# A change to a kernel

A Trainium2 kernel in raw Bass. Each change is traced through the code before it is run; then its result is given, and at the end why.

## The inputs

From the reference program:

~~~python
kernel_name = 'mk_vit_tower_d2_tok_img512_r4_66d335'
~~~

The reference program's inputs, by name, type and shape:

~~~text
x: float32 [8, 32, 32, 29]
L0_tok_W: float32 [29, 128]
L0_attn_Wq: float32 [128, 128]
L0_attn_bq: float32 [128]
L0_attn_Wk: float32 [128, 128]
L0_attn_bk: float32 [128]
L0_attn_Wv: float32 [128, 128]
L0_attn_bv: float32 [128]
L0_attn_Wo: float32 [128, 128]
L0_attn_bo: float32 [128]
L0_attn_gamma: float32 [128]
L0_attn_beta: float32 [128]
L0_ffn_attn_w: float32 [128, 1]
L0_ffn_attn_b: float32 [1]
L0_ffn_gate_w: float32 [128, 8]
L0_ffn_gate_b: float32 [8]
L0_ffn_w1: float32 [8, 128, 512]
L0_ffn_b1: float32 [8, 512]
L0_ffn_w2: float32 [8, 512, 128]
L0_ffn_b2: float32 [8, 128]
L1_attn_W_qkv: float32 [128, 384]
L1_attn_b_qkv: float32 [384]
L1_attn_W_proj: float32 [128, 128]
L1_attn_b_proj: float32 [128]
L1_ffn_Wr: float32 [128, 8]
L1_ffn_W1: float32 [8, 128, 512]
L1_ffn_b1: float32 [8, 512]
L1_ffn_W2: float32 [8, 512, 128]
L1_ffn_b2: float32 [8, 128]
~~~

## The kernel

This version passes the check below. Parts that the changes do not touch are left out, as marked.

~~~python
from contextlib import ExitStack
import concourse.bass as bass
from concourse import mybir
F32 = mybir.dt.float32
F32R = mybir.dt.float32r
BF16 = mybir.dt.bfloat16
I32 = mybir.dt.int32
U32 = mybir.dt.uint32
ALU = mybir.AluOpType
ACT = mybir.ActivationFunctionType
AX = mybir.AxisListType.X
P = 128
# ... lines 13 to 103 left out
class Shared:
# ... lines 105 to 108 left out
        self.nc, self.B, self.T, self.K, self.E, self.D = nc, B, T, K, E, D
# ... lines 110 to 231 left out
    def logits(self, dve, i, ps, freed):
        nc, n = self.nc, self.size(i)
        dve.wait_ge(self.gate_ps, i * 3 + 3)
        nc.vector.tensor_tensor(self.lg[0:n, 0, :], ps[0:n, 0:self.E], self.gate_b[0:n, :], ALU.add).then_inc(freed, 1)
        dve.drain()
        nc.vector.tensor_reduce(self.nmx[0:n, :], self.lg[0:n, 0, :], AX, ALU.max, negate=True).then_inc(self.top_done, 1)
# ... lines 238 to 332 left out
def embed_and_attend(nc, H, ident, half, mean1, rstd1, score1, experts, shared, gate, chosen, ins, B, S, D, NH):
# ... lines 334 to 337 left out
    CPB = S // CH
# ... lines 339 to 357 left out
    GATES = {1: "biased", 2: "shift", 5: "sums", 6: "weights", 9: 0, 11: 1, 13: 2, 15: 3, 17: 4, 19: 5, 21: "pooled", 22: "logits", 27: "ranks",
# ... lines 359 to 369 left out
    with ExitStack() as ctx:
# ... lines 371 to 582 left out
        def _(pe):
# ... lines 584 to 663 left out
            def batch(b, par, prior, more):
                uses = psA_uses(b, prior)
                for m in range(BURSTS):
# ... lines 667 to 683 left out
                    if not more and GATES.get(m) in ("weights", "pooled", "logits"):
# ... lines 685 to 708 left out
        def _(dve):
# ... lines 710 to 835 left out
            def make_gates(part):
# ... lines 837 to 846 left out
                elif part == "logits":
                    shared.logits(dve, 0, psA, psA_free)
# ... lines 849 to 1057 left out
class Rest:
# ... lines 1059 to 1080 left out
    def dve(self, dve, m, n):
# ... lines 1082 to 1117 left out
        elif (m, n) == (10, 0):
            s.logits(dve, 1, self.ps, self.freed)
# ... lines 1120 to 1127 left out
    CPB = S // CH
# ... lines 1129 to 1192 left out
def block_attention(nc, H, queue, counts, row, idx, sent, tile_e, tile_row, parts, w1, w1_in, ident, half, ins, B, S, D):
# ... lines 1194 to 1198 left out
    CPB = S // CH
# ... lines 1200 to 1207 left out
    with ExitStack() as ctx:
# ... lines 1209 to 1217 left out
        before, all_ones = c.sb("before", [P, P]), c.sb("all_ones", [P, P])
# ... lines 1219 to 1227 left out
        same, left, pos, both = (c.sb(n, [P, T, E]) for n in ("same", "left", "pos", "both"))
# ... lines 1229 to 1245 left out
        (w_in, cleared, ready, var_x, root_x, var_z, root_z, f_done, x_ps, hi_done, x_done, xt_done, qk_ps, qk_done, v_ps, v_done, s_ps,
         sub_done, exp_done, diag_done, o_ps, o_done, p_ps, h_done, zn_done, z_ps, z_done, l_ps, gap_done, ex_done, row_done, sel_done,
         pos_ps, slot_done, tab_in, n_ps, n_done, planned, padded) = (c.sem(n) for n in (
            "w_in cleared ready var_x root_x var_z root_z f_done x_ps hi_done x_done xt_done qk_ps qk_done v_ps v_done s_ps "
            "sub_done exp_done diag_done o_ps o_done p_ps h_done zn_done z_ps z_done l_ps gap_done ex_done row_done sel_done "
            "pos_ps slot_done tab_in n_ps n_done planned padded").split())
# ... lines 1252 to 1273 left out
        def _(pool):
# ... lines 1275 to 1277 left out
            def send(n, lo, hi):
                pool.wait_ge(slot_done, n + 1)
                pool.wait_ge(row_done, n + 1)
                for i in range(lo, hi):
                    k, t = divmod(i, T)
                    pool.indirect_dma_start(queue, bass.IndirectOffsetOnAxis(ap=idx[n % NROW][:, k, t:t + 1], axis=0),
                                            row[n % NROW][:, k, t, :], None).then_inc(sent[n % NROW], 16)
            nc.gpsimd.memset(diag[:, :, :], 0.0)
            nc.gpsimd.memset(all_ones[:, :], 1.0)
            nc.gpsimd.memset(counts[:, :], 0.0)
            pool.drain()
            pool.sem_inc(cleared, 1)
            root(norm_x, var_x, root_x, 0)
            root(norm_x, var_x, root_x, 1)
            for b in range(B):
                if b >= 2:
                    send(b - 2, 0, 3)
                if b + 2 < B:
                    root(norm_x, var_x, root_x, b + 2)
                if b >= 2:
                    send(b - 2, 3, 12)
                root(norm_z, var_z, root_z, b)
                if b >= 2:
                    send(b - 2, 12, 2 * T)
            send(B - 2, 0, 2 * T)
            send(B - 1, 0, 2 * T)
            for p in range(NROW):
                pool.wait_ge(sent[p], len(range(p, B, NROW)) * 16 * K * T)
        @block.scalar
        def _(act):
            def first_bits(n, ch):
                nc.scalar.activation(x_hi[:, ch * CH:(ch + 1) * CH], xT[:, ch * CH:(ch + 1) * CH], ACT.Copy).then_inc(hi_done, 1)
            def places(n, ch):
                act.wait_ge(x_ps, n * CPB + (ch + 1))
                nc.scalar.activation(xT[:, :].rearrange("d (s i) -> d i s", i=SB)[:, ch * SB // 2:(ch + 1) * SB // 2, :],
                                     psX[ch][:, :].rearrange("d (i s) -> d i s", s=SB), ACT.Copy).then_inc(xt_done, 1)
            def copy_z(n, ch):
                if n and ch == 0:
                    act.wait_ge(l_ps, n)
                act.wait_ge(z_ps, n * CPB + (ch + 1))
                nc.scalar.activation(zT[:, ch * CH:(ch + 1) * CH], psQ[ch][:, :], ACT.Copy).then_inc(z_done, 1)
            def copy_rows(n):
                act.wait_ge(zn_done, n + 1)
                nc.scalar.activation(row[n % NROW][:, 1, :, 0:D], row[n % NROW][:, 0, :, 0:D], ACT.Copy).then_inc(row_done, 1)
            def queries_keys(n, ch):
                if n and ch == 0:
                    act.wait_ge(s_ps, n)
                for i in range(2):
                    act.wait_ge(qk_ps, n * 4 + (2 * ch + i + 1))
                    nc.scalar.activation(qk[i][:, ch * CH:(ch + 1) * CH], psQ[i][:, :], ACT.Identity, bias=bcol[:, i:i + 1]).then_inc(qk_done, 1)
            def values(n):
                for h in range(2):
                    act.wait_ge(v_ps, n * 2 + (h + 1))
                    nc.scalar.activation(v[:, h * TPC:(h + 1) * TPC, :], psX[h][:, :].rearrange("p (i d) -> p i d", d=D), ACT.Copy).then_inc(v_done, 1)
            def attended(b):
                tokens = oT[:, :].rearrange("d (i s) -> d s i", s=SB)
                if b:
                    act.wait_ge(p_ps, b * 2)
                for h in range(2):
                    act.wait_ge(o_ps, b * 2 + (h + 1))
                    nc.scalar.activation(tokens[:, h * SB // 2:(h + 1) * SB // 2, :], psO[h][:, :].rearrange("d (s i) -> d s i", i=SB),
                                         ACT.Identity, bias=bcol[:, 2:3]).then_inc(o_done, 1)
            def route_exp(n):
                act.wait_ge(gap_done, n + 1)
                nc.scalar.activation(ex[:, :], gap[:, :], ACT.Exp).then_inc(ex_done, 1)
            act.wait_ge(w_in, W_IN)
            for ch in range(CPB):
                places(0, ch)
            act.drain()
            for ch in range(CPB):
                first_bits(0, ch)
            for ch in range(CPB):
                queries_keys(0, ch)
            values(0)
            for b in range(B):
                if b + 1 < B:
                    places(b + 1, 0)
                act.wait_ge(sub_done, b + 1)
                nc.scalar.activation(pr[:, :, :], sc[:, :, :], ACT.Exp, scale=SCALE).then_inc(exp_done, 1)
                if b + 1 < B:
                    places(b + 1, 1)
                    act.drain()
                    for ch in range(CPB):
                        first_bits(b + 1, ch)
# ... lines 1362 to 1376 stand in the diff
            route_exp(B - 1)
        @block.tensor
        def _(pe):
            def turn(n):
                pe.wait_ge(f_done, n + 1)
                for ch in range(CPB):
                    if n:
                        pe.wait_ge(v_done, (n - 1) * 2 + (ch + 1))
                    for i in range(TPC):
                        last = nc.tensor.transpose(psX[ch][:, i * P:(i + 1) * P], f[n % 2][:, ch * TPC + i, :], ident[:, :])
                    last.then_inc(x_ps, 1)
            def turn_z(n):
                pe.wait_ge(zn_done, n + 1)
                for ch in range(CPB):
                    for i in range(TPC):
                        last = nc.tensor.transpose(psQ[ch][:, i * P:(i + 1) * P], row[n % NROW][:, 0, ch * TPC + i, 0:D], ident[:, :])
# ... lines 1393 to 1398 stand in the diff
                        pe.wait_ge(qk_done, n * 4 + (i + 1))
                    product(nc, psQ[i][:, :], w_hi[:, i, :], w_lo[:, i, :], x_hi[:, cols], x_lo[:, cols]).then_inc(qk_ps, 1)
            def place(src, s):
                return src[:, s * SB:(s + 1) * SB]
            def values(n):
                pe.wait_ge(xt_done, n * CPB + CPB)
                for g in range(G):
                    last = nc.tensor.matmul(psX[g // TPC][:, g % TPC * D:(g % TPC + 1) * D], xT[:, g * P:(g + 1) * P], w_v[:, :], start=True, stop=True)
                    if g % TPC == TPC - 1:
                        last.then_inc(v_ps, 1)
            def scores(n):
                pe.wait_ge(qk_done, n * 4 + 4)
                if n:
                    pe.wait_ge(sub_done, n)
                for g in range(G):
                    for a in range(SG):
                        last = nc.tensor.matmul(psS[a * SB:(a + 1) * SB, g * SB:(g + 1) * SB], place(qk[0], g * SG + a), place(qk[1], g * SG + a),
                                                start=True, stop=True)
                last.then_inc(s_ps, 1)
            def attend(b):
                pe.wait_ge(diag_done, b + 1)
                pe.wait_ge(v_done, b * 2 + 2)
                for h in range(2):
                    if b:
                        pe.wait_ge(h_done, (b - 1) * 2 + (h + 1))
                    for i in range(TPC):
                        g = h * TPC + i
                        last = nc.tensor.matmul(psO[h][:, i * P:(i + 1) * P], v[:, g, :], diag[:, g, :], start=True, stop=True)
                    last.then_inc(o_ps, 1)
            def output(b):
                pe.wait_ge(o_done, b * 2 + 2)
                for h in range(2):
                    nc.tensor.matmul(psO[h][:, :], ones_r[:, :], b_lo[:, :], start=True, stop=False)
                    nc.tensor.matmul(psO[h][:, :], ones_r[:, :], b_hi[:, :], start=False, stop=False)
                    for i in range(TPC):
                        t = h * TPC + i
                        last = nc.tensor.matmul(psO[h][:, i * P:(i + 1) * P], oT[:, t * P:(t + 1) * P], w_proj[:, :], start=False, stop=(i == TPC - 1))
                    last.then_inc(p_ps, 1)
            def logits(n):
                pe.wait_ge(z_done, (n + 1) * CPB)
                if n:
                    pe.wait_ge(sel_done, n)
                for t in range(T):
                    last = nc.tensor.matmul(psR[:, t * E:(t + 1) * E], zT[:, t * P:(t + 1) * P], w_r[:, :], start=True, stop=True)
                last.then_inc(l_ps, 1)
            def positions(n):
                pe.wait_ge(sel_done, n + 1)
                if n:
                    pe.wait_ge(slot_done, n)
                nc.tensor.matmul(psR[:, TE:2 * TE], before[:, :], both[:, :, :], start=True, stop=False)
                nc.tensor.matmul(psR[:, TE:2 * TE], all_ones[:, :], counts[:, :].unsqueeze(1).broadcast_to([P, T, E]), start=False, stop=False)
                for d in range(1, T):
                    last = nc.tensor.matmul(psR[:, TE + d * E:2 * TE], all_ones[:, :], both[:, 0:T - d, :], start=False, stop=(d == T - 1))
                last.then_inc(pos_ps, 1)
            pe.wait_ge(ready, 1)
            pe.wait_ge(cleared, 1)
            turn(0)
            for ch in range(CPB):
                project(0, ch)
            values(0)
            scores(0)
            for b in range(B):
                if b + 1 < B:
# ... lines 1462 to 1478 stand in the diff
            pe.wait_ge(slot_done, B)
            nc.tensor.matmul(psS[:, 0:E], all_ones[:, :], counts[:, :], start=True, stop=True).then_inc(n_ps, 1)
        @block.vector
        def _(dve):
            def tile(n, i):
                return H[:, bass.ds(n * T + i, 1), :]
            def moments_of(n, norm, var):
                stat, mv, veps, _ = norm
                moments(nc, dve, lambda i: tile(n, i), stat, mv, veps, var, T)
            def apply_x(n):
                dve.wait_ge(root_x, n + 1)
                standardise(nc, lambda i: tile(n, i), lambda i: f[n % 2][:, i:i + 1, :], norm_x[1], norm_x[3], T).then_inc(f_done, 1)
            def apply_z(n):
                dve.wait_ge(root_z, n + 1)
                if n >= NROW:
                    dve.wait_ge(sent[n % NROW], n // NROW * (16 * K * T))
                standardise(nc, lambda i: tile(n, i), lambda i: row[n % NROW][:, 0, i:i + 1, 0:D], norm_z[1], norm_z[3], T).then_inc(zn_done, 1)
            def split_x(n):
                for ch in range(CPB):
                    cols = slice(ch * CH, (ch + 1) * CH)
                    dve.wait_ge(hi_done, n * CPB + (ch + 1))
                    nc.vector.tensor_tensor(x_lo[:, cols], xT[:, cols], x_hi[:, cols].bitcast(F32), ALU.subtract).then_inc(x_done, 1)
            def shift(b):
                s = psS[:, 0:SC].rearrange("p (g j) -> p g j", j=SB)
                dve.wait_ge(s_ps, b + 1)
                nc.vector.tensor_reduce(mx[:, :], s, AX, ALU.max)
                dve.drain()
                nc.vector.tensor_tensor(sc[:, :, :], s, mx[:, :].unsqueeze(2).broadcast_to([P, G, SB]), ALU.subtract).then_inc(sub_done, 1)
            def weights(b):
                dve.wait_ge(exp_done, b + 1)
                nc.vector.tensor_reduce(sm[:, :], pr[:, :, :], AX, ALU.add)
                dve.drain()
                nc.vector.reciprocal(sm[:, :], sm[:, :])
                dve.drain()
                nc.vector.tensor_tensor(pr[:, :, :], pr[:, :, :], sm[:, :].unsqueeze(2).broadcast_to([P, G, SB]), ALU.mult)
                dve.drain()
                if b:
                    dve.wait_ge(o_ps, b * 2)
                for a in range(SG):
                    rows = slice(a * SB, (a + 1) * SB)
                    last = nc.vector.transpose(diag[rows, :, rows], pr[rows, :, :])
                last.then_inc(diag_done, 1)
            def add(b):
                for h in range(2):
                    dve.wait_ge(p_ps, b * 2 + (h + 1))
                    out = H[:, bass.ds(b * T + h * TPC, TPC), :]
                    nc.vector.tensor_tensor(out, out, psO[h][:, :].rearrange("p (i d) -> p i d", d=D), ALU.add).then_inc(h_done, 1)
                dve.drain()
            def choose(n):
                whole = [P, T, E]
                order = rev[:, :, :].broadcast_to(whole)
                lg = psR[:, 0:TE].rearrange("p (t e) -> p t e", e=E)
                dve.wait_ge(l_ps, n + 1)
                for k, src in ((0, lg), (1, left[:, :, :])):
                    nc.vector.tensor_reduce(top[:, k, :], src, AX, ALU.max)
                    dve.drain()
                    nc.vector.tensor_tensor(same[:, :, :], src, top[:, k, :].unsqueeze(2).broadcast_to(whole), ALU.is_equal)
                    dve.drain()
                    nc.vector.tensor_tensor(same[:, :, :], same[:, :, :], order, ALU.mult)
                    dve.drain()
                    nc.vector.tensor_reduce(first_[:, k, :], same[:, :, :], AX, ALU.max)
                    dve.drain()
                    nc.vector.tensor_tensor(sel[:, k, :, :], order, first_[:, k, :].unsqueeze(2).broadcast_to(whole), ALU.is_equal)
                    dve.drain()
                    if k == 0:
                        nc.vector.scalar_tensor_tensor(left[:, :, :], sel[:, 0, :, :], HIDE, lg, ALU.mult, ALU.add)
                        dve.drain()
                nc.vector.tensor_tensor(both[:, :, :], sel[:, 0, :, :], sel[:, 1, :, :], ALU.add).then_inc(sel_done, 1)
                nc.vector.tensor_tensor(gap[:, :], top[:, 1, :], top[:, 0, :], ALU.subtract).then_inc(gap_done, 1)
                dve.drain()
                nc.vector.tensor_reduce(newc[:, :], both[:, :, :].rearrange("p t e -> p e t"), AX, ALU.add)
            def route(n):
                r = row[n % NROW]
                dve.wait_ge(ex_done, n + 1)
                nc.vector.tensor_scalar(den[:, :], ex[:, :], 1.0, None, ALU.add)
                dve.wait_ge(pos_ps, n + 1)
                nc.vector.tensor_tensor(pos[:, :, :], psR[:, TE:2 * TE].rearrange("p (t e) -> p t e", e=E),
                                        base[:, :, :].broadcast_to([P, T, E]), ALU.add)
                dve.drain()
                nc.vector.reciprocal(r[:, 0, :, D + 1:D + 2], den[:, :].unsqueeze(2))
                nc.vector.tensor_tensor(vals[:, :, :, :], sel[:, :, :, :], pos[:, :, :].unsqueeze(1).broadcast_to([P, K, T, E]), ALU.mult)
                dve.drain()
                nc.vector.tensor_tensor(r[:, 1, :, D + 1:D + 2], ex[:, :].unsqueeze(2), r[:, 0, :, D + 1:D + 2], ALU.mult)
                nc.vector.tensor_reduce(slot[:, :, :], vals[:, :, :, :], AX, ALU.add)
                nc.vector.tensor_copy(r[:, :, :, D:D + 1].bitcast(I32), place_of[:, :, n * T:(n + 1) * T].unsqueeze(3))
                nc.vector.tensor_tensor(counts[:, :], counts[:, :], newc[:, :], ALU.add)
                dve.drain()
                nc.vector.tensor_copy(idx[n % NROW][:, :, :], slot[:, :, :])
                dve.drain()
                dve.sem_inc(slot_done, 1)
            def plan():
                dve.wait_ge(n_ps, 1)
                nc.vector.tensor_copy(n_f[:, 0, :], psS[0:1, 0:E])
                dve.drain()
                nc.vector.tensor_copy(n_i[:, :], n_f[:, 0, :]).then_inc(n_done, 1)
                nc.vector.tensor_tensor(mark[:, :, :], n_f[:, 0, :].unsqueeze(2).broadcast_to([1, E, M]), steps[:, :, :].broadcast_to([1, E, M]), ALU.is_gt)
                dve.drain()
                nc.vector.tensor_reduce(tiles[:, 0, :], mark[:, :, :], AX, ALU.add)
                dve.drain()
                nc.vector.tensor_tensor(upto[:, :, :], upto[:, :, :], tiles[:, :, :].broadcast_to([1, E, E]), ALU.mult)
                dve.drain()
                nc.vector.tensor_reduce(ends[:, 0, :], upto[:, :, :], AX, ALU.add)
                dve.drain()
                nc.vector.tensor_tensor(over[:, :, :], ends[:, :, :].broadcast_to([1, N, E]), number[:, :].unsqueeze(2).broadcast_to([1, N, E]), ALU.is_le)
                dve.drain()
                nc.vector.tensor_reduce(e_f[:, :], over[:, :, :], AX, ALU.add)
                nc.vector.tensor_tensor(part[:, :, :], over[:, :, :], tiles[:, :, :].broadcast_to([1, N, E]), ALU.mult)
                dve.drain()
                nc.vector.tensor_reduce(done_f[:, :], part[:, :, :], AX, ALU.add)
                dve.drain()
                nc.vector.tensor_tensor(row_f[:, :], number[:, :], done_f[:, :], ALU.subtract)
                dve.drain()
                nc.vector.tensor_scalar(row_f[:, :], row_f[:, :], float(CH), None, ALU.mult)
                nc.vector.tensor_scalar(done_f[:, :], e_f[:, :], float(STRIDE), None, ALU.mult)
                dve.drain()
                nc.vector.tensor_tensor(row_f[:, :], row_f[:, :], done_f[:, :], ALU.add)
                dve.drain()
                nc.vector.tensor_scalar(row_f[:, :], row_f[:, :], float(E * STRIDE), None, ALU.min)
                nc.vector.tensor_scalar(e_f[:, :], e_f[:, :], float(E - 1), None, ALU.min)
                dve.drain()
                nc.vector.tensor_copy(tile_row[:, :], row_f[:, :])
                nc.vector.tensor_copy(tile_e[:, :], e_f[:, :])
                dve.drain()
                dve.sem_inc(planned, 1)
            moments_of(0, norm_x, var_x)
            nc.vector.memset(ones[:, :], 1.0)
            dve.drain()
            nc.vector.tensor_copy(ones_r[:, :], ones[:, :])
            dve.wait_ge(w_in, W_IN)
            split_f32r(nc, dve, b_hi[:, :], b_lo[:, :], brow[:, :])
            split_f32r(nc, dve, w_hi[:, :, :], w_lo[:, :, :], w_qk[:, :, :]).then_inc(ready, 1)
            apply_x(0)
            dve.drain()
            moments_of(1, norm_x, var_x)
            split_x(0)
            apply_x(1)
            nc.vector.memset(pad[:, :, :], 0.0)
            dve.wait_ge(tab_in, 16 * 4)
            dve.drain()
            nc.vector.tensor_copy(pad[:, :, D:D + 1].bitcast(I32), pad_place[:, :, :])
            dve.wait_ge(cleared, 1)
            for b in range(B):
                shift(b)
                if b + 2 < B:
                    moments_of(b + 2, norm_x, var_x)
# ... lines 1624 to 1638 stand in the diff
def token_experts(nc, queue, result, tile_e, tile_row, ident, parts, w, w_in, B, S, D):
    E, _, WIDE = parts.shape
    NB = (WIDE - 1) // (4 * P)
    N = tile_e.shape[1]
    NW = len(w)
    assert NB == 4
    with ExitStack() as ctx:
        c = Core(nc, ctx, "f1")
        rows = [c.sb(f"rows{i}", [P, TPC, ROW]) for i in range(2)]
        meta = [c.sb(f"meta{i}", [P, TPC, 2]) for i in range(5)]
        idx = [c.sb(f"idx{i}", [P, TPC], U32) for i in range(2)]
        out = [c.sb(f"out{i}", [P, TPC, D]) for i in range(2)]
        x_ps, t_ps, t_read, y_done, meta_done, out_ready = (c.sem(n) for n in "x_ps t_ps t_read y_done meta_done out_ready".split())
        rows_in, sent = ([c.sem(f"{n}{i}") for i in range(2)] for n in ("rows_in", "sent"))
        block = ctx.enter_context(nc.Block())
        @block.sync
        def _(sp):
            def load_rows(m):
                first = sp.value_load(tile_row[0:1, m:m + 1], min_val=0, max_val=E * (B * S + CH))
                if m >= 2:
                    sp.wait_ge(meta_done, m - 1)
                    sp.wait_ge(x_ps, m - 1)
                sp.dma_start(rows[m % 2][:, :, :], queue[bass.ds(first, CH), :].rearrange("(p i) c -> p i c", p=P)).then_inc(rows_in[m % 2], 16)
            def load_parts(m):
                e = sp.value_load(tile_e[0:1, m:m + 1], min_val=0, max_val=E - 1)
                if m >= NW:
                    sp.wait_ge(y_done, m - NW + 1)
                sp.dma_start(w[m % NW][:, :], parts[bass.ds(e, 1), :, :].rearrange("o p c -> p (o c)")).then_inc(w_in[m % NW], 16)
            for m in range(NW):
                load_rows(m)
            for m in range(NW, N):
                load_rows(m)
                load_parts(m)
        @block.gpsimd
        def _(pool):
            for m in range(N):
                i = m % 2
                pool.wait_ge(out_ready, m + 1)
                for j in range(TPC):
                    pool.indirect_dma_start(result, bass.IndirectOffsetOnAxis(ap=idx[i][:, j:j + 1], axis=0), out[i][:, j, :], None,
                                            bounds_check=2 * B * S - 1, oob_is_err=False).then_inc(sent[i], 16)
            for i in range(2):
                pool.wait_ge(sent[i], len(range(i, N, 2)) * 16 * TPC)
        def w_wait(eng, m):
            eng.wait_ge(w_in[m % NW], (m // NW + 1) * 16)
        def rows_wait(eng, m):
            eng.wait_ge(rows_in[m % 2], (m // 2 + 1) * 16)
        def rows_next(dve, m):
            rows_wait(dve, m)
            nc.vector.tensor_copy(meta[m % 5][:, :, :], rows[m % 2][:, :, D:D + 2]).then_inc(meta_done, 1)
        def weigh(dve, psT, m):
            if m >= 2:
                dve.wait_ge(sent[m % 2], m // 2 * 16 * TPC)
            nc.vector.tensor_copy(idx[m % 2][:, :].bitcast(I32).unsqueeze(2), meta[m % 5][:, :, 0:1].bitcast(I32))
            last = nc.vector.tensor_tensor(out[m % 2][:, :, :], psT[:, :].rearrange("p (i d) -> p i d", d=D),
                                           meta[m % 5][:, :, 1:2].broadcast_to([P, TPC, D]), ALU.mult)
            dve.drain()
            dve.sem_inc(out_ready, 1)
            return last
        expert_items(nc, c, block, N, 1, ident, lambda m: w[m % NW], w_wait, lambda m: rows[m % 2], ACT.Identity, rows_wait, rows_next, weigh,
                     x_ps, t_ps, t_read, y_done, NB, D)
def add_results(nc, H, result, out, B, S, D):
    T = S // P
    K = 2
    with ExitStack() as ctx:
        c = Core(nc, ctx, "out")
        y = [c.sb(f"y{b}", [P, K, T, D]) for b in range(B)]
        y_in = [c.sem(f"y_in{b}") for b in range(B)]
        summed, stored = c.sem("summed"), c.sem("stored")
        with nc.Block() as block:
            def load(eng, b):
                rows = result[b * K * S:(b + 1) * K * S, :]
                eng.dma_start(y[b][:, :, :, :], rows.rearrange("(p k t) d -> p k t d", p=P, k=K)).then_inc(y_in[b], 16)
            @block.sync
            def _(sp):
                for b in range(0, B, 2):
                    load(sp, b)
                for b in range(B):
                    sp.wait_ge(summed, b + 1)
                    sp.dma_start(out[b * S:(b + 1) * S, :].rearrange("(t p) d -> p t d", p=P), H[:, b * T:(b + 1) * T, :]).then_inc(stored, 16)
# ... lines 1719 to 1732 left out
    B, S, D, NH = 8, 1024, 128, 8
# ... lines 1734 to 1775 left out
    S, D = h * w, g["L0_tok_W"].shape[1]
# ... lines 1777 to 1786 left out
    E, B = 8, b
# ... lines 1788 to 1821 left out
    S, D = shape[1] * shape[2], inputs["L0_tok_W"].shape[1]
# ... lines 1823 to 1828 left out
~~~

## The check

Each version is built for the chip and then run in the instruction-level simulator with its race detector on. The run must end, and the outputs must be finite and agree with the reference within bounds. A version can fail by a data race, a semaphore race, a deadlock, NaN or inf, wrong values, a read of memory that it has not written, or a refusal by the build. The simulator fills memory that was never written with NaN and refuses most reads of bytes that still belong to an earlier tile.

## Change 1, to the kernel above

~~~diff
--- before.py
+++ after.py
@@ -1362,15 +1362,16 @@
                 if b:
                     for ch in range(CPB):
                         copy_z(b - 1, ch)
+                attended(b)
+                if b + 1 < B:
+                    queries_keys(b + 1, 0)
                 if b:
                     copy_rows(b - 1)
-                attended(b)
+                if b + 1 < B:
+                    queries_keys(b + 1, 1)
+                    values(b + 1)
                 if b:
                     route_exp(b - 1)
-                if b + 1 < B:
-                    for ch in range(CPB):
-                        queries_keys(b + 1, ch)
-                    values(b + 1)
             for ch in range(CPB):
                 copy_z(B - 1, ch)
             copy_rows(B - 1)
@@ -1393,6 +1394,8 @@
                     last.then_inc(z_ps, 1)
             def project(n, ch):
                 pe.wait_ge(x_done, n * CPB + (ch + 1))
+                if n >= 2 and ch == 0:
+                    pe.wait_ge(z_done, (n - 1) * CPB)
                 cols = slice(ch * CH, (ch + 1) * CH)
                 for i in range(2):
                     if ch:
@@ -1462,17 +1465,18 @@
                     turn(b + 1)
                 if b:
                     turn_z(b - 1)
-                    logits(b - 1)
                 attend(b)
                 if b + 1 < B:
                     project(b + 1, 0)
                 output(b)
                 if b:
-                    positions(b - 1)
+                    logits(b - 1)
                 if b + 1 < B:
                     project(b + 1, 1)
                     values(b + 1)
                     scores(b + 1)
+                if b:
+                    positions(b - 1)
             turn_z(B - 1)
             logits(B - 1)
             positions(B - 1)
@@ -1624,15 +1628,15 @@
                 weights(b)
                 if b + 1 < B:
                     split_x(b + 1)
-                if b:
-                    choose(b - 1)
                 if b + 2 < B:
                     apply_x(b + 2)
                 add(b)
                 moments_of(b, norm_z, var_z)
                 if b:
+                    choose(b - 1)
+                apply_z(b)
+                if b:
                     route(b - 1)
-                apply_z(b)
             choose(B - 1)
             route(B - 1)
             plan()
~~~

### Trace

1. Hunks, in order.
- ScalarE loop: new order `copy_z(b-1)`, `attended(b)`, `queries_keys(b+1,0)`, `copy_rows(b-1)`, `queries_keys(b+1,1)`, `values(b+1)`, `route_exp(b-1)`. Touches psQ, qk, zT, row, ex.
- `project`: adds `pe.wait_ge(z_done, (n - 1) * CPB)` for n ≥ 2, ch = 0. Touches psQ.
- TensorE loop: `logits(b-1)` moves after `output(b)`; `positions(b-1)` moves after `scores(b+1)`. Touches psR, zT, both, counts.
- VectorE loop: `choose(b-1)` moves after `moments_of(b, norm_z)`; `route(b-1)` moves after `apply_z(b)`. Touches psR, sel, row, sent, slot_done.

2. Constants. `qk_ps` counts `n * 4 + (2 * ch + i + 1)`, so CPB = 2. B = 8, S = 1024, T = 8, K = 2. The line defining NROW is left out; `len(range(p, B, NROW))` and `n // NROW` allow values other than 2.

3. Can `project(b+1,0)` overwrite psQ before `copy_z(b-1)` reads it? `logits` formerly stood between them with its `z_done` wait. The new wait with n = b+1 is 2b: b = 1 gives 2, b = 6 gives 12. `copy_z(0..b-1)` supply exactly 2b increments, which closes it. `copy_z` needs only `turn_z(b-1)` and `l_ps ≥ b-1` from `logits(b-2)`, both issued earlier.

4. Can `turn_z(b-1)` overwrite psQ before `queries_keys(b,1)` reads it? `scores(b)` precedes it and waits `qk_done ≥ 4b+4`. `project(b+1,1)` waits `qk_done ≥ n*4+i+1`, supplied by `queries_keys(b+1,0)`, which needs `attend(b)`, `project(b+1,0)` and `s_ps ≥ b+1`; all come earlier on TensorE.

5. psR. `logits(n)` waits `sel_done ≥ n`. Does it collide with `route(n-1)` reading `psR[:, TE:2*TE]`, 64 fp32 columns further on in the same tensor? `logits(b-1)` follows `output(b)`, then `attend(b)` before it waits `diag_done ≥ b+1` from `weights(b)`, which follows `route(b-2)` and its drains on VectorE. For the tail, `turn_z(7)` waits `zn_done ≥ 8` from `apply_z(7)`, and `route(6)` now comes after `apply_z(7)`. So `logits(7)` writes columns 0–63 with nothing ordering it after `route(6)` reads columns 64–127. The Trainium skill, "PSUM — Partial Sum Buffer", states that disjoint columns of one bank and quadrant still collide. psR's declaration is left out, but `psR[:, 0:2*TE]` spans 512 bytes, inside one bank if bank-aligned. This is a possible conflict at trip 7.

6. Does `positions(b-1)` collide with `choose(b-1)`? `sel_done ≥ b` rides on the `both` add, after the last drained read of `lg`. `counts` is guarded by `slot_done ≥ b-1`. No conflict there.

7. Cycle through GpSimd? `apply_z(b)` waits `root_z ≥ b+1`. The pool reaches `root(norm_z, b)` after `send(b-2, ...)`, needing `slot_done ≥ b-1` from `route(b-2)` in trip b-1: satisfied. `apply_z(b)` then waits `sent[b % NROW] ≥ b // NROW * 256`, i.e. all 16 DMAs of `send(b-NROW)`. With NROW = 2, `send(b-2, 12, 16)` follows the root directly and needs only `slot_done ≥ b-1`, `row_done ≥ b-1`. With NROW = 3 the send is older still. Neither needs `route(b-1)`, so this chain runs.

8. Cycle through `route(b-1)`? It waits `ex_done ≥ b` and `pos_ps ≥ b`. `route_exp(b-1)` follows `values(b+1)` on ScalarE, needing TensorE `values(b+1)`, after `logits(b-1)` (`sel_done ≥ b-1`, from the previous trip). `copy_rows(b-1)` needs `zn_done ≥ b`, from trip b-1. `scores(b+1)` needs `sub_done ≥ b+1` from `shift(b)`. `positions(b-1)` needs `choose(b-1)`, which needs `logits(b-1)`. Every arrow points backward; trips 0, 3 and 7 complete.

9. Overwrites by `choose(n)`. `gap` against `route_exp(n-1)`: `route(n-1)` waited `ex_done ≥ n`. `both` against `positions(n-1)`: `route(n-1)` waited `pos_ps ≥ n`. `ex` rewritten by `route_exp(n)` after `gap_done ≥ n+1`, later than `route(n-1)`. `newc` is written undrained, but `apply_z` and route's drains precede its read. zT: `copy_z(n,0)` waits `l_ps ≥ n`. In the tail, `choose(7)` follows `route(6)`, whose final drain covers `sel`.

10. Middle trips: `positions(b-1)` writes psR; `logits(b)` follows on the same queue; `route(b-1)` reads; `logits(b)` sits after `attend(b+1)`, ordered as in step 5. In the tail, TensorE runs `positions(6)`, `turn_z(7)`, then `logits(7)` waits `z_done ≥ 16` and `sel_done ≥ 7` (`choose(6)`). `copy_z(7)` follows `route_exp(6)`, which only releases `route(6)`'s start. Formerly `route(6)` preceded `apply_z(7)`, so `zn_done ≥ 8` ordered it; that edge is gone.

11. Weighing. No deadlock, no illegal operand, no unwritten read. The one open fault is TensorE `logits(7)` writing psR columns 0–63 against VectorE `route(6)` reading columns 64–127 of the same bank, with no wait between them. The bytes are disjoint, so values survive absent a collision. The forecast is a PSUM bank conflict reported as a race.

Verdict before the run: it fails with a data race (chance of passing: 30 in 100).

### Result

The version failed with a data race.

~~~text
PsumBankConflict: PSUM bank conflict (core 0): PE WRITE(a1_psR) and the earlier DVE READ(a1_psR) both use PSUM bank 7, partitions 0-31, and nothing orders them: the earlier instruction is DVE instruction #2167 and engine PE is only synchronized with DVE instructions through #2165.
Prior Instruction I-16859 : DVE TensorTensor wait:S[a1_pos_ps]>=7 out=[dt.float32@a1_pos_set:[[64, 128], [1, 64]]] in=[dt.float32@a1_psR_set+64:[[512, 128], [1, 64]], dt.float32@a1_base_set:[[8, 128], [0, 8], [1, 8]]] op=AluOpType.add 
Current Instruction I-15880 :  PE Matmult wait:S[a1_sel_done]>=7 out=[dt.float32@a1_psR_set:[[512, 128], [1, 8]]] in=[dt.float32@a1_w_r_set:[[8, 128], [1, 8]], dt.float32@a1_zT_set:[[1024, 128], [1, 128]]] start_tensor_calc=True stop_tensor_calc=True tile_size=(128, 128) tile_position=(0, 0) 
~~~

## Trying a fix

Steps 5 and 10 found it: the PE Matmult with `wait:S[a1_sel_done]>=7` is the tail `logits(7)`, the DVE read behind `a1_pos_ps>=7` is `route(6)`. Moving `route(b - 1)` after `apply_z(b)` removed the order; `slot_done >= n` in `logits(n)` restores it.

~~~diff
--- before.py
+++ after.py
@@ -1442,4 +1442,5 @@
                 if n:
                     pe.wait_ge(sel_done, n)
+                    pe.wait_ge(slot_done, n)
                 for t in range(T):
                     last = nc.tensor.matmul(psR[:, t * E:(t + 1) * E], zT[:, t * P:(t + 1) * P], w_r[:, :], start=True, stop=True)
~~~

`route(n - 1)` raises `slot_done` to n after its drained psR read, so `logits(n)` comes later. The risk is a cycle: `route(6)` needs `positions(6)`, which TensorE issues before `logits(7)`, and `route_exp(6)`, which does not need `logits(7)`. Middle trips wait on a route of the previous trip. The next increment, from `route(n)`, follows `logits(n)` through `pos_ps`. A second fault that the first one hid remains possible, but psQ, row and `ex` recount cleanly. Chance of passing: 90 in 100.

The patched version passed the check.

The run confirms that the added wait orders `logits(7)` after `route(6)` and that no cycle follows in the simulator; the patched version was not run on a chip. It cures the fault and keeps every hunk. It gives up the overlap of `logits(7)` with the rest of `route(6)`. The kept `sel_done` wait, and the `slot_done` wait in `positions`, are now implied. No hunk was tested alone.

## Why change 1 failed

The rule comes from the Trainium skill, "PSUM — Partial Sum Buffer": two engines on one bank and quadrant must be ordered even at disjoint columns.

In the passing kernel `route(6)` ran before `apply_z(7)`, so `turn_z(7)`'s wait for `zn_done` ≥ 8 ordered TensorE after that read. In the loop `attend(b)` supplies the order through `diag_done`; the tail has no `attend`.

On a chip (not run), an overlap raises `PSUM_COLLISION` and can corrupt the read; only timing would prevent it.

The trace in hindsight. Step 5 decided it and step 10 confirmed it.

Step 5 rested on left-out lines for `TE` = 64 and the placement of `psR` ("inside one bank if bank-aligned"). The message settles both: the read starts at offset 64 with 64 columns, rows are 512 fp32 long, and both accesses use bank 7. Steps 2 and 7 rested on `K` and `NROW` of `block_attention`, whose definitions are left out; the printed `K = 2` belongs to `add_results`. The patched version keeps each engine's instruction order and passes, which agrees with steps 7 and 8 finding no cycle in the simulator.

To carry over. When raw Bass work is reordered across loop trips, list for each PSUM bank and quadrant that two of TensorE, ScalarE and VectorE access what orders their accesses, reads and writes alike, disjoint columns included. Recheck the lines after the loop separately, since an order borrowed from another wait in the loop body can be absent there.
